# A change to a kernel

A Trainium2 kernel in raw Bass. Each change is traced through the code before it is run; then its result is given, and at the end why.

## The inputs

From the reference program:

~~~python
kernel_name = 'mk_flamingo_gated_d2_seqx_r8_64de3c'
~~~

The reference program's inputs, by name, type and shape:

~~~text
x: float32 [2, 256, 128]
ctx_1024: float32 [2, 512, 128]
g_xattn: float32 [2]
g_ffn: float32 [2]
L0_xattn_Wq: float32 [128, 128]
L0_xattn_bq: float32 [128]
L0_xattn_Wk: float32 [128, 128]
L0_xattn_bk: float32 [128]
L0_xattn_Wv: float32 [128, 128]
L0_xattn_bv: float32 [128]
L0_xattn_Wo: float32 [128, 128]
L0_xattn_bo: float32 [128]
L0_ffn_gate_w: float32 [8, 128]
L0_ffn_ln_w: float32 [128]
L0_ffn_ln_b: float32 [128]
L0_ffn_fc1s: float32 [8, 512, 128]
L0_ffn_b1s: float32 [8, 512]
L0_ffn_fc2s: float32 [8, 128, 512]
L0_ffn_b2s: float32 [8, 128]
L1_xattn_W_Q: float32 [128, 128]
L1_xattn_b_Q: float32 [128]
L1_xattn_W_K: float32 [128, 128]
L1_xattn_b_K: float32 [128]
L1_xattn_W_V: float32 [128, 128]
L1_xattn_b_V: float32 [128]
L1_xattn_W_O: float32 [128, 128]
L1_xattn_b_O: float32 [128]
L1_ffn_router_w: float32 [16, 128]
L1_ffn_gate_up_proj: float32 [16, 128, 256]
L1_ffn_down_proj: float32 [16, 128, 128]
L1_ffn_shared_gate_w: float32 [512, 128]
L1_ffn_shared_up_w: float32 [512, 128]
L1_ffn_shared_down_w: float32 [128, 512]
~~~

## The kernel

This version passes the check below. Parts that the changes do not touch are left out, as marked.

~~~python
from contextlib import ExitStack
import concourse.bass as bass
from concourse import mybir
P = 128
D = 128
NB = 2
SQ = 256
SK = 512
T = NB * SQ
NT = T // P
KC = SK // P
H = 16
DH = D // H
EPS = 1e-5
SCALE = DH ** -0.5
E0 = 8
CAP0 = T // E0
FF0 = 512
FC0 = FF0 // P
PR0 = E0 * CAP0 // P
E1 = 16
F1 = 128
WIN = 128
LAST = T - WIN
PLACES = T + WIN
WIDE = PLACES + WIN
PC1 = PLACES // P
MORE = T // WIN
SF = 512
SFC = SF // P
TERMS = [(i, j) for i in range(3) for j in range(3)]
NROW = len(TERMS) * DH
MROW = NROW
TERM_END = 64
GH = 4
NG = H // GH
UNITS = NB * NG
C_VEC = 0
V_BQ, V_BK, V_BV, V_LNW, V_LNB, V_BQ1, V_BK1, V_BV1 = range(8)
C_B1 = 8
C_GATE = C_B1 + E0 * FC0
C_ROUT = C_GATE + E0
C_END = C_ROUT + E1
K_ID = 0
K_HE = K_ID + P
K_HS = K_HE + H
K_RANK = K_HS + H
K_WSEL = K_RANK + E1
K_TRI = K_WSEL + PR0 * 3 * E0
K_IOTA = K_TRI + P
K_ONE = K_IOTA + CAP0
K_END = K_ONE + P
ALU = mybir.AluOpType
ACT = mybir.ActivationFunctionType
AX_X = mybir.AxisListType.X
# ... lines 56 to 58 left out
def build(nc, x, small, consts, selq, onerows, gates, rows, ctxT, w0, w1, fc1T, fc2, b2, shGU, shD, gateup, down, kscr, out):
    with ExitStack() as ctx:
        def sb(name, shape, dt=F32):
            return ctx.enter_context(nc.sbuf_tensor(name, shape, dt))
        def sem(name):
            return ctx.enter_context(nc.semaphore(name))
        bank = ctx.enter_context(nc.psum_tensor("bank", [P, 8, 512], F32))
# ... lines 66 to 72 left out
        w1_sb = sb("w1_sb", [P, 4, D])
# ... lines 74 to 76 left out
        shGU_sb = sb("shGU_sb", [P, 2, SF])
# ... lines 78 to 80 left out
        def vec(n):
            return small_sb[:, C_VEC + n:C_VEC + n + 1]
        arena = sb("arena", [P, 6 * NT * SK])
        def at(pos, n, pattern, dt=F32, **k):
            v = arena[:, pos:pos + n]
            return (v.bitcast(dt) if dt is not F32 else v).rearrange(pattern, **k)
        def view(n, pattern, **k):
            return at(n * NT * SK, NT * SK, pattern, **k)
        down_sb = view(0, "p (e d) -> p e d", e=E1)
        res_b = sb("res_b", [P, NT, D])
        res = [res_b, x_sb, res_b, x_sb]
        ln_in = [x_sb, res[0], res[1], res[2]]
        normed = [sb(f"normed{k}", [P, NT, D]) for k in range(2)] * 2
        normedT = [sb(f"normedT{k}", [P, NT, P]) for k in range(2)] * 2
# ... lines 95 to 98 left out
        tanhg = sb("tanhg", [P, 4])
# ... lines 100 to 108 left out
        xb_sb = sb("xb", [P, NT, D])
# ... lines 110 to 112 left out
        def late_view(at, n, pattern, dt=F32, **k):
            v = late[:, at:at + n]
            return (v.bitcast(dt) if dt is not F32 else v).rearrange(pattern, **k)
# ... lines 116 to 123 left out
        att = [sb("att", [P, NT, H, DH])] * 2
        attT = [sb("attT", [P, NT, P])] * 2
# ... lines 126 to 128 left out
        score = sb("score", [P, NT, E0])
# ... lines 130 to 184 left out
        sel1 = late_view(0, 1280, "p (i s) -> p i s", BF16, i=NT)
        sel1T = at(2 * GH * KC * SQ, PC1 * T, "p (c t) -> p c t", c=PC1)
        zT = late_view(1280, WIDE, "p s -> p s")
        sgate = va1_flat[:, 1792:2816].rearrange("p (k s) -> p k s", k=2)
# ... lines 189 to 194 left out
        iota_places = late_view(6912, PLACES, "p s -> p s")
        L = {n: sem("load_" + n) for n in ("x", "small", "const", "gates", "rows", "ctx", "selq", "w0", "w1", "fc1", "fc2",
                                           "b2", "sh", "gu", "down")}
        S = {n: sem(n) for n in (
            "half_set", "vchain", "gchain", "tanh_done", "consts_bf", "bvcol_set", "k0_ps", "v0_ps", "k0_sb", "va0_sb",
            "bias0_ps", "bias0_sb", "xb0", "xb1", "nT0_ps", "nT0_sb", "q0_ps", "q0_sb", "sc0_ps", "shift0", "probs0_sb",
            "p0T_ps", "p0T_sb", "pv0_ps", "att0", "attT0_ps", "attT0_sb", "o0_ps", "nT1_ps", "nT1_sb", "lg0_ps",
            "sh0", "ex0", "score_sb", "scT_ps", "chosenT_sb", "chosen_ps", "chosen_sb", "cum0_ps", "sel0_sb",
            "sel0T_ps", "sel0T_sb", "yn_sb", "yn_p1", "yn_r1", "yn_p2", "yn_p3", "score3_sb", "yT_ps", "yT_sb",
            "kept_ps", "kept_sb", "b2w_sb", "fc1_ps", "hid_sb", "hidg_sb", "fc2_ps", "moe0_sb", "sc_ps", "xg_sb",
            "k1_ps", "v1_ps", "bias1_ps", "k1_sb", "va1_zero", "va1_sb", "bias1_sb", "k3_sb", "kpack_zero", "qpack_zero", "kpack_in", "nT2_ps",
            "nT2_sb", "q1_ps", "q1_sb", "q3_sb", "ring_full", "ring_free", "minus_max_set", "mrow_ps", "mrow_sb", "mrow_in", "qp_ps", "qpack_sb", "kscr_out", "s1_ps",
            "probs1_sb", "pv1_ps", "outT1_sb", "attT1_ps", "attT1_sb", "o1_ps", "nT3_ps", "nT3_sb", "lg1_ps",
            "mx16_sb", "sig_e", "oh_sb", "cum1_ps", "sel1_sb", "zn_sb", "zn_p1", "zn_r1", "zn_p2", "zn_p3",
            "shg_ps", "shg_sb", "shh_sb", "shd_ps", "xs_sb", "sel1T_ps", "sel1T_sb", "zT_ps", "zT_sb", "gu_ps", "gate1_sb", "hid1_sb",
            "down_ps", "moe1T_sb", "moe1_ps", "moe1_sb", "iota_places_set", "count_ps", "starts_set", "general_set", "final_ps", "res3", "sigma_sb", "stored")}
        LN_MV = [sem(f"ln_meanvar{k}") for k in range(5)]
        LN_RS = [sem(f"ln_rstd{k}") for k in range(5)]
        RES = sem("residual")
        LN_N = sem("ln_normed")
        PACKB = [6, 2, 3, 4, 7]
        SELB = [2, 2, 3, 3, 7]
        FINB = [0, 1, 2, 3]
        SCB = [6, 7, 0, 1]
        block = ctx.enter_context(nc.Block())
        @block.sync
        def _(sp):
            sp.dma_start(x_sb[:], x).then_inc(L["x"], 16)
            sp.dma_start(const_sb[:], consts).then_inc(L["const"], 16)
            sp.dma_start(ctxT_sb[:], ctxT).then_inc(L["ctx"], 16)
            sp.dma_start(w0_sb[:], w0).then_inc(L["w0"], 16)
            sp.dma_start(w1_sb[:], w1).then_inc(L["w1"], 16)
            sp.dma_start(selq_bf[:], selq).then_inc(L["selq"], 16)
            sp.dma_start(fc1T_sb[:], fc1T).then_inc(L["fc1"], 16)
            sp.dma_start(fc2_sb[:], fc2).then_inc(L["fc2"], 16)
            sp.dma_start(shGU_sb[:], shGU).then_inc(L["sh"], 16)
            sp.dma_start(shD_sb[:], shD).then_inc(L["sh"], 16)
            sp.wait_ge(S["kpack_zero"], 1)
            sp.dma_start(kpack[MROW:MROW + 2, :, :], onerows).then_inc(S["kpack_in"], 16)
            sp.wait_ge(S["k3_sb"], 1)
            sp.dma_start(kscr, k3[:]).then_inc(S["kscr_out"], 16)
            sp.wait_ge(S["kscr_out"], 16)
            for n, (i, j) in enumerate(TERMS):
# ... lines 238 to 240 left out
            sp.dma_start(gateup_sb, gateup).then_inc(L["gu"], 16)
            for u in range(UNITS):
                b, g = divmod(u, NG)
                sp.wait_ge(S["mrow_sb"], u + 1)
                for part in range(2):
                    sp.dma_start(qpack[MROW + part:MROW + part + 1, g * GH:(g + 1) * GH, b * SQ:(b + 1) * SQ],
                                 mrow[part * GH:(part + 1) * GH, u % 2, :]).then_inc(S["mrow_in"], 16)
            sp.wait_ge(S["pv1_ps"], UNITS)
            sp.dma_start(down_sb, down).then_inc(L["down"], 16)
            for i in range(NT):
                sp.wait_ge(S["res3"], i + 1)
                sp.dma_start(out[:, i, :], res[3][:, i, :]).then_inc(S["stored"], 16)
            sp.wait_ge(S["stored"], 16 * NT)
        @block.gpsimd
        def _(pool):
# ... lines 256 to 262 left out
            def ln_rstd(k, i):
                pool.wait_ge(LN_MV[k], i + 1)
                pool.tensor_scalar(rstd[:, k, i:i + 1], meanvar[:, k, i, 1:2], EPS, None, ALU.add)\
                    .then_inc(S["gchain"], 1)
                gc[0] += 1
                pool.wait_ge(S["gchain"], gc[0])
                pool.tensor_tensor(rstd[:, k, i:i + 1], rstd[:, k, i:i + 1], minus_half[:, i:i + 1], ALU.pow)\
                    .then_inc(LN_RS[k], 1)
            gc = [0]
            def link(ins):
                gc[0] += 1
                ins.then_inc(S["gchain"], 1)
                pool.wait_ge(S["gchain"], gc[0])
            def residual_bias(l, src):
                pool.wait_ge(S["tanh_done"], 1)
                pool.wait_ge(S[f"bias{l}_sb"], 1)
                link(pool.tensor_scalar(gbias[:, l, :], bias[:, l, :], tanhg[:, l:l + 1], None, ALU.mult))
                if l:
                    pool.wait_ge(RES, (1 + 1) * NT)
                for i in range(NT):
                    pool.tensor_tensor(xb_sb[:, i, :], src[:, i, :], gbias[:, l, :], ALU.add).then_inc(S[f"xb{l}"], 1)
            for i in range(NT):
                ln_rstd(0, i)
# ... lines 286 to 296 left out
            for i in range(NT):
                pool.wait_ge(LN_RS[4], i + 1)
                pool.tensor_scalar(yn[:, i, :], normed[1][:, i, :], meanvar[:, 4, i, 0:1], rstd[:, 4, i:i + 1],
                                   ALU.subtract, ALU.mult).then_inc(S["yn_sb"], 1)
            pool.wait_ge(S["yn_p1"], 1)
            pool.tensor_tensor(ynr[:], yn[:], yn3[:, 0, :, :], ALU.subtract).then_inc(S["yn_r1"], 1)
# ... lines 303 to 316 left out
            for i in range(NT):
                if i == 0:
                    link(pool.tensor_scalar(xg[:], normed[1][:], tanhg[:, 2:3], None, ALU.mult))
                pool.tensor_tensor(xg[:, i, :], xg[:, i, :], res[0][:, i, :], ALU.add).then_inc(S["xg_sb"], 1)
            pool.wait_ge(S["kept_sb"], 1)
            pool.wait_ge(L["b2"], 16)
# ... lines 323 to 332 left out
            for i in range(NT):
                ln_rstd(3, i)
            pool.wait_ge(S["s1_ps"], UNITS * GH)
            pool.iota(iota_places, [[1, PLACES]], base=0, channel_multiplier=0,
                      allow_small_or_imprecise_dtypes=True).then_inc(S["iota_places_set"], 1)
# ... lines 338 to 347 left out
        def _(pe):
            def mm(o, lhsT, rhs, start=True, stop=True, **k):
                return pe.matmul(o, lhsT, rhs, start=start, stop=stop, **k)
# ... lines 351 to 354 left out
            def transpose(o, src, n=P):
                return pe.transpose(o, src, ident[0:n, 0:n])
            pe.wait_ge(L["const"], 16)
            for i in range(NT):
                pe.wait_ge(LN_N, 0 * NT + i + 1)
                transpose(bank[:, 4 + i, 0:P], normed[0][:, i, :]).then_inc(S["nT0_ps"], 1)
            for i in range(NT):
                pe.wait_ge(S["nT0_sb"], i + 1)
                if i >= 2:
                    pe.wait_ge(S["q0_sb"], i - 1)
                mm(bank[:, 2 + i % 2, 0:P], w0_sb[:, 0, :], normedT[0][:, i, :]).then_inc(S["q0_ps"], 1)
            pe.wait_ge(S["k0_sb"], NB)
            for i in range(NT):
# ... lines 368 to 392 left out
            for i in range(NT):
                pe.wait_ge(S["att0"], i + 1)
                transpose(bank[:, i, 0:P], att[0][:, i, :, :]).then_inc(S["attT0_ps"], 1)
            for i in range(NT):
                pe.wait_ge(S["attT0_sb"], i + 1)
                mm(bank[:, 4 + i, 0:D], attT[0][:, i, :], w0_sb[:, 3, :]).then_inc(S["o0_ps"], 1)
            for i in range(NT):
                pe.wait_ge(LN_N, 1 * NT + i + 1)
                transpose(bank[:, i, 0:P], normed[1][:, i, :]).then_inc(S["nT1_ps"], 1)
            pe.wait_ge(L["small"], 16)
            for i in range(NT):
# ... lines 404 to 412 left out
            for b in range(NB):
                mm(bank[:, b, :], w1_sb[:, 1, :], ctxT_sb[:, b * SK:(b + 1) * SK]).then_inc(S["k1_ps"], 1)
            for c in range(NB * KC):
                mm(bank[:, 2 + c // KC, (c % KC) * P:(c % KC + 1) * P], ctxT_sb[:, c * P:(c + 1) * P],
                   w1_sb[:, 2, :]).then_inc(S["v1_ps"], 1)
            mm(bank[:, 6, 0:D], bvcol[:, 1, :], w1_sb[:, 3, :], stop=False)
            mm(bank[:, 6, 0:D], const_sb[0:1, K_ONE:K_ONE + P], rows_sb[0:1, 1, :], start=False).then_inc(S["bias1_ps"], 1)
# ... lines 420 to 424 left out
            def count_before(pb, mask, n):
                for i in range(NT):
                    for k in range(i):
                        mm(bank[:, pb, i * n:(i + 1) * n], ones_bf[:], mask[:, k, :], start=k == 0, stop=False)
                    ins = mm(bank[:, pb, i * n:(i + 1) * n], tri_bf[:], mask[:, i, :], start=i == 0)
                return ins
# ... lines 431 to 482 left out
            for i in range(NT):
                pe.wait_ge(LN_N, 2 * NT + i + 1)
                transpose(bank[:, 2 + i, 0:P], normed[2][:, i, :]).then_inc(S["nT2_ps"], 1)
            for i in range(NT):
                pe.wait_ge(S["nT2_sb"], i + 1)
                mm(bank[:, SCB[i], 0:P], w1_sb[:, 0, :], normedT[2][:, i, :]).then_inc(S["q1_ps"], 1)
            pe.wait_ge(S["q1_sb"], NT)
            pe.wait_ge(S["q3_sb"], 1)
            pe.wait_ge(L["selq"], 16)
            ring = [0]
            def next_ring():
                n = ring[0]
                ring[0] += 1
                before = [k for k in range(n) if RING_BANK[k] == RING_BANK[n]]
                if not before:
                    if RING_BANK[n] == PACKB[GH]:
                        pe.wait_ge(S["qpack_sb"], H)
                elif RING[before[-1]][0] == "max":
                    pe.wait_ge(S["mrow_sb"], RING[before[-1]][1] + 1)
                else:
                    pe.wait_ge(S["ring_free"], READ[before[-1]])
                return RING_BANK[n]
            def pack_q(h):
                if h >= GH:
                    pe.wait_ge(S["qpack_sb"], h)
                for part in range(3):
                    ins = mm(bank[0:NROW, PACKB[min(h, GH)], :], selq_bf[:, part, h, :], q3[:, part, :],
                             start=part == 0, stop=part == 2)
                ins.then_inc(S["qp_ps"], 1)
            def raw_scores(u, j, qt):
                b, g = divmod(u, NG)
                h = g * GH + j
                t0 = b * SQ + qt * P
                r = next_ring()
                mm(bank[:, r, :], qpack[:, h, t0:t0 + P], kpack[:, h, b * SK:(b + 1) * SK])\
                    .then_inc(S["ring_full"], 1)
            def max_rows(u):
                r = next_ring()
                pe.wait_ge(S["minus_max_set"], u + 1)
                for qt in range(2):
                    ins = pe.transpose(bank[0:2 * GH, r, :].bitcast(BF16)[:, qt * P:(qt + 1) * P],
                                       minus_max[:, u % 2, qt, :, :], ident_bf[:])
                ins.then_inc(S["mrow_ps"], 1)
            def scores(u, j):
# ... lines 527 to 529 left out
                if n >= 2:
                    pe.wait_ge(S["probs1_sb"], n - 1)
                if j == 0:
                    pe.wait_ge(S["mrow_in"], 32 * (u + 1))
# ... lines 534 to 538 left out
            def weighted(u, kc):
                b, g = divmod(u, NG)
                if kc == 0:
                    pe.wait_ge(S["probs1_sb"], (u + 1) * GH)
                    if u >= 1:
                        pe.wait_ge(S["outT1_sb"], u)
                for j in range(GH):
                    ins = mm(bank[32 * j:32 * j + 32, 6, 0:SQ], va1[:, b * KC + kc, g * GH + j, :],
                             probs1[:, (u % 2) * GH + j, kc, :], start=kc == 0, stop=kc == KC - 1)
                if kc == KC - 1:
                    ins.then_inc(S["pv1_ps"], 1)
            def out_rows(u):
                pe.wait_ge(S["outT1_sb"], u + 1)
                r = next_ring()
                for qt in range(2):
                    ins = transpose(bank[:, r, qt * P:(qt + 1) * P], outT1[:, u % 2, qt * P:(qt + 1) * P])
                ins.then_inc(S["ring_full"], 1)
            pack_q(0)
            pack_q(1)
            pe.wait_ge(S["kpack_in"], 16 * (len(TERMS) + 1))
            for s in range(UNITS + 5):
                for j in range(GH):
                    if s < min(UNITS, NG):
                        pe.wait_ge(S["qpack_sb"], s * GH + j + 1)
                    if s < UNITS:
                        raw_scores(s, j, 0)
                    if 0 <= s - 2 < UNITS:
                        scores(s - 2, j)
                    if s < UNITS:
                        raw_scores(s, j, 1)
                    if j == max_slot(s) and 0 <= s - 1 < UNITS:
                        max_rows(s - 1)
                    if j == 2 and 0 <= s - 4 < UNITS:
                        out_rows(s - 4)
                    if s * GH + j + 2 < H:
                        pack_q(s * GH + j + 2)
                    if 0 <= s - 3 < UNITS:
                        for kc in ((), (0,), (1, 2), (3,))[j]:
                            weighted(s - 3, kc)
            pe.wait_ge(S["ring_free"], READ[-1])
            for i in range(NT):
                transpose(bank[:, 2 + i, 0:P], att[1][:, i, :, :]).then_inc(S["attT1_ps"], 1)
            for i in range(NT):
                pe.wait_ge(S["attT1_sb"], i + 1)
                mm(bank[:, SCB[i], 0:D], attT[1][:, i, :], w1_sb[:, 3, :]).then_inc(S["o1_ps"], 1)
            for i in range(NT):
                pe.wait_ge(LN_N, 3 * NT + i + 1)
                transpose(bank[:, 2 + i, 0:P], normed[3][:, i, :]).then_inc(S["nT3_ps"], 1)
            for i in range(NT):
                pe.wait_ge(S["nT3_sb"], i + 1)
                mm(bank[:, 6, i * E1:(i + 1) * E1], normedT[3][:, i, :], small_sb[:, C_ROUT:C_ROUT + E1])\
                    .then_inc(S["lg1_ps"], 1)
            pe.wait_ge(L["sh"], 32)
            first = []
            def load_starts(n):
                pe.wait_ge(S["starts_set"], 1)
                for e in range(len(first), min(len(first) + n, E1)):
                    first.append(pe.value_load(starts_int[0:1, e:e + 1], min_val=0, max_val=PLACES))
            for f in range(SFC):
                if f >= 2:
                    pe.wait_ge(S["shh_sb"], f - 1)
                for k in range(2):
                    ins = mm(bank[:, 2 + 2 * (f % 2) + k, :], shGU_sb[:, k, f * P:(f + 1) * P], normedT[3][:])
                    if (f, k) == (0, 0):
                        pe.wait_ge(S["oh_sb"], 1)
                        for i in range(NT):
                            cnt = mm(bank[:, 6, NT * E1:(NT + 1) * E1], ones_bf[:], oh[:, i, :],
                                     start=i == 0, stop=i == NT - 1)
                        cnt.then_inc(S["count_ps"], 1)
                        count_before(7, oh, E1).then_inc(S["cum1_ps"], 1)
                ins.then_inc(S["shg_ps"], 1)
                if f:
                    load_starts((4, 3, 2)[f - 1])
            def no_window(at_bank):
                for w, n in ((0, T), (1, WIDE - T)):
                    mm(bank[:, at_bank + w, 0:n], zeros_bf[:], selq_bf[:].rearrange("p k h r -> p (k h r)")[:, 0:n])
            pe.wait_ge(S["shh_sb"], SFC - 1)
            for i in range(NT):
                pe.wait_ge(S["sel1_sb"], i + 1)
                for c in range(PC1):
                    ins = pe.transpose(bank[:, SELB[c], :].bitcast(BF16)[:, (c % 2) * T + i * P:(c % 2) * T + (i + 1) * P],
                                       sel1[:, i, c * P:(c + 1) * P], ident_bf[:])
                ins.then_inc(S["sel1T_ps"], 1)
            no_window(0)
# ... lines 623 to 636 left out
            def shared_down(i):
                for f in range(SFC):
                    ins = mm(bank[:, 6, i * P:(i + 1) * P], shh[:, f, i * P:(i + 1) * P], shD_sb[:, f, :],
                             start=f == 0, stop=f == SFC - 1)
                return ins
# ... lines 642 to 646 left out
            def gate_up(e, at):
                for k, o in ((0, gate_ps), (1, up_ps)):
                    ins = mm(o[:, bass.ds(at, WIN)], gateup_sb[:, e, k * F1:(k + 1) * F1], zT[:, bass.ds(at, WIN)])
                return ins
            def project(e, at):
                return mm(down_ps[:, bass.ds(at, WIN)], down_sb[:, e, :], hid1[:, bass.ds(at, WIN)])
            def general(one):
                for e in range(E1):
                    for k in range(MORE):
                        n = e * MORE + k
                        one(e, pe.value_load(general_int[0:1, n:n + 1], min_val=0, max_val=PLACES))
# ... lines 658 to 665 left out
            gate_up(E1 - 1, first[E1 - 1]).then_inc(S["gu_ps"], 1)
            pe.wait_ge(L["sh"], 32)
            pe.wait_ge(S["sel1T_sb"], PC1)
            no_window(2)
# ... lines 670 to 691 left out
        def _(act):
            act.wait_ge(L["gates"], 16)
            act.activation(tanhg[:], gates_sb[:], ACT.Tanh).then_inc(S["tanh_done"], 1)
            def copies(ps, sbs, dst, src):
                for i in range(NT):
                    act.wait_ge(S[ps], i + 1)
                    act.copy(dst(i), src(i)).then_inc(S[sbs], 1)
            act.wait_ge(L["small"], 16)
            copies("nT0_ps", "nT0_sb", lambda i: normedT[0][:, i, :], lambda i: bank[:, 4 + i, 0:P])
# ... lines 701 to 703 left out
            for i in range(NT):
                act.wait_ge(S["shift0"], i + 1)
                act.activation(probs0[:, i, :], shifted[:, i, :], ACT.Exp, scale=SCALE).then_inc(S["probs0_sb"], 1)
                if i == 0:
                    act.wait_ge(S["bias0_ps"], 1)
                    act.copy(bias[:, 0, :], bank[:, 0, 0:D]).then_inc(S["bias0_sb"], 1)
            copies("p0T_ps", "p0T_sb", lambda i: probs0T[:, i, :], lambda i: bank[:, i, :])
            copies("attT0_ps", "attT0_sb", lambda i: attT[0][:, i, :], lambda i: bank[:, i, 0:P])
# ... lines 712 to 723 left out
            act.wait_ge(S["bias1_ps"], 1)
            act.copy(bias[:, 1, :], bank[:, 6, 0:D]).then_inc(S["bias1_sb"], 1)
            act.wait_ge(S["yn_sb"], NT)
            act.copy(yn3[:, 0, :, :], yn[:]).then_inc(S["yn_p1"], 1)
            act.wait_ge(S["yn_r1"], 1)
            act.copy(yn3[:, 1, :, :], ynr[:]).then_inc(S["yn_p2"], 1)
            act.wait_ge(S["sel0T_ps"], NT)
            for c in range(PR0):
                act.copy(sel0T[:, c, :], bank[:, c, 0:T // 2].bitcast(BF16)).then_inc(S["sel0T_sb"], 1)
            for c in range(PR0):
                act.wait_ge(S["hid_sb"], c + 1)
                act.activation(hidg[:, c, :, :, :], hid[:, c, :, :, :], ACT.Gelu_apprx_tanh).then_inc(S["hidg_sb"], 1)
            copies("nT2_ps", "nT2_sb", lambda i: normedT[2][:, i, :], lambda i: bank[:, 2 + i, 0:P])
            for i in range(NT):
                act.wait_ge(S["q1_ps"], i + 1)
                act.activation(q1[:, i * P:(i + 1) * P], bank[:, SCB[i], 0:P], ACT.Identity, bias=vec(V_BQ1))\
                    .then_inc(S["q1_sb"], 1)
            act.wait_ge(S["qpack_zero"], 1)
            def pack(h):
                act.wait_ge(S["qp_ps"], h + 1)
                act.copy(qpack[0:NROW, h, :], bank[0:NROW, PACKB[min(h, GH)], :]).then_inc(S["qpack_sb"], 1)
            act.activation(sig[:, 0, :], gates_sb[:], ACT.Exp)
            pack(0)
            pack(1)
            for s in range(UNITS + 5):
                for j in range(GH):
                    if j == 0 and 0 <= s - 4 < UNITS:
                        u = s - 4
                        act.wait_ge(S["pv1_ps"], u + 1)
                        if u >= 2:
                            act.wait_ge(S["ring_full"], OUT_ITEM[u - 2])
                        act.copy(outT1[:, u % 2, :], bank[:, 6, 0:SQ]).then_inc(S["outT1_sb"], 1)
                    if 0 <= s - 2 < UNITS:
                        n = (s - 2) * GH + j
                        act.wait_ge(S["s1_ps"], n + 1)
                        if s - 2 >= 2:
                            act.wait_ge(S["pv1_ps"], s - 3)
                        act.activation(probs1[:, n % (2 * GH), :, :],
                                       bank[:, 2 + 2 * (n % 2):4 + 2 * (n % 2), :], ACT.Exp, scale=SCALE)\
                            .then_inc(S["probs1_sb"], 1)
                    if j == max_slot(s) and 0 <= s - 1 < UNITS:
                        u = s - 1
                        act.wait_ge(S["mrow_ps"], u + 1)
                        if u >= 2:
                            act.wait_ge(S["mrow_in"], 32 * (u - 1))
                        act.copy(mrow[:, u % 2, :], bank[0:2 * GH, RING_BANK[RING.index(("max", u))], :].bitcast(BF16)[:, 0:SQ]).then_inc(S["mrow_sb"], 1)
                    if s * GH + j + 2 < H:
                        pack(s * GH + j + 2)
            copies("attT1_ps", "attT1_sb", lambda i: attT[1][:, i, :], lambda i: bank[:, 2 + i, 0:P])
            copies("nT3_ps", "nT3_sb", lambda i: normedT[3][:, i, :], lambda i: bank[:, 2 + i, 0:P])
            act.wait_ge(S["mx16_sb"], 1)
            act.activation(sig[:, 0, :], mx16[:], ACT.Exp, scale=-1.0).then_inc(S["sig_e"], 1)
            for f in range(SFC):
                act.wait_ge(S["shg_ps"], f + 1)
                if f >= 2:
                    act.wait_ge(S["shh_sb"], f - 1)
                act.activation(sgate[:, f % 2, :], bank[:, 2 + 2 * (f % 2), :], ACT.Silu).then_inc(S["shg_sb"], 1)
                if f == 0:
                    act.wait_ge(S["zn_sb"], NT)
                    act.copy(zn3[:, 0, :, :], zn[:]).then_inc(S["zn_p1"], 1)
                if f == 1:
                    act.wait_ge(S["zn_r1"], 1)
                    act.copy(zn3[:, 1, :, :], znr[:]).then_inc(S["zn_p2"], 1)
            act.wait_ge(S["sel1T_ps"], NT)
            for c in reversed(range(PC1)):
                act.copy(sel1T[:, c, :], bank[:, SELB[c], :].bitcast(BF16)[:, (c % 2) * T:(c % 2 + 1) * T])\
                    .then_inc(S["sel1T_sb"], 1)
            for w, n in ((0, T), (1, PLACES - T)):
                act.wait_ge(S["zT_ps"], w + 1)
                act.copy(zT[:, w * T:w * T + n], bank[:, 6 + w, 0:n]).then_inc(S["zT_sb"], 1)
            act.wait_ge(S["gu_ps"], 1)
            act.activation(gate1, bank[:, 0:2, :].rearrange("p b n -> p (b n)")[:, 0:WIDE], ACT.Silu)\
                .then_inc(S["gate1_sb"], 1)
            act.wait_ge(S["down_ps"], 1)
            act.copy(moe1T, bank[:, 2:4, :].rearrange("p b n -> p (b n)")[:, 0:PLACES]).then_inc(S["moe1T_sb"], 1)
            act.wait_ge(S["moe1_ps"], 1)
            act.copy(moe1, bank[:, 4:6, :].rearrange("p b n -> p (b n)")[:, 0:PLACES]).then_inc(S["moe1_sb"], 1)
        @block.vector
        def _(dve):
            chain = [0]
            def link(ins):
                chain[0] += 1
                ins.then_inc(S["vchain"], 1)
                dve.wait_ge(S["vchain"], chain[0])
            def ln_stats(k, i, src):
                link(dve.bn_stats(stats[:, k, i, :], src))
                dve.bn_aggr(meanvar[:, k, i, :], stats[:, k, i, :]).then_inc(LN_MV[k], 1)
            def ln_apply(k, i):
                dve.wait_ge(LN_RS[k], i + 1)
                dve.tensor_scalar(normed[k][:, i, :], ln_in[k][:, i, :], meanvar[:, k, i, 0:1], rstd[:, k, i:i + 1],
                                  ALU.subtract, ALU.mult).then_inc(LN_N, 1)
            dve.wait_ge(L["x"], 16)
            for i in range(NT):
# ... lines 817 to 834 left out
            def masked_v(b):
                dve.wait_ge(S["v0_ps"], (b + 1) * KC)
                for c in range(b * KC, (b + 1) * KC):
                    dve.tensor_tensor(va0[:, c, :, 0:DH],
                                      bank[:, 2 + b, (c % KC) * P:(c % KC + 1) * P].rearrange("p (h d) -> p h d", d=DH),
                                      hs.unsqueeze(2).to_broadcast([P, H, DH]), ALU.mult).then_inc(S["va0_sb"], 1)
            for i in range(NT):
                dve.wait_ge(S["sc0_ps"], i + 1)
# ... lines 843 to 853 left out
            for i in range(NT):
# ... lines 855 to 857 left out
                dve.tensor_tensor(att[0][:, i, :, :], pv[:, :, 0:DH],
                                  rden0[:, i, :].unsqueeze(2).to_broadcast([P, H, DH]), ALU.mult).then_inc(S["att0"], 1)
            for i in range(NT):
                dve.wait_ge(S["o0_ps"], i + 1)
                dve.wait_ge(S["xb0"], i + 1)
                dve.scalar_tensor_tensor(out=res[0][:, i, :], in0=bank[:, 4 + i, 0:D], scalar=tanhg[:, 0:1],
                                         in1=xb_sb[:, i, :], op0=ALU.mult, op1=ALU.add).then_inc(RES, 1)
                dve.wait_ge(RES, 0 * NT + i + 1)
                ln_stats(1, i, res[0][:, i, :])
            for i in range(NT):
                ln_apply(1, i)
            for i in range(NT):
                dve.wait_ge(LN_N, 1 * NT + i + 1)
                ln_stats(4, i, normed[1][:, i, :])
            dve.wait_ge(S["lg0_ps"], NT)
# ... lines 873 to 899 left out
            dve.wait_ge(S["yT_ps"], 1)
            dve.tensor_scalar(yT[:], bank[:, 4, :], vec(V_LNW), vec(V_LNB), ALU.mult, ALU.add).then_inc(S["yT_sb"], 1)
            dve.wait_ge(S["kept_ps"], 1)
            link(dve.tensor_tensor(keptp[:], bank[:, 5, 0:PR0 * 3 * E0].rearrange("p (c k) -> p c k", k=3 * E0),
                                   const_sb[:, K_WSEL:K_WSEL + PR0 * 3 * E0].rearrange("p (c k) -> p c k", k=3 * E0),
                                   ALU.mult))
            dve.tensor_reduce(kept[:], keptp[:], AX_X, ALU.add).then_inc(S["kept_sb"], 1)
            for c in range(PR0):
                dve.wait_ge(S["fc1_ps"], c + 1)
                dve.tensor_tensor(
                    hid[:, c, :, :, :].rearrange("p u f s -> p (u f) s"),
                    bank[:, SCB[c], :].rearrange("p (k s) -> p k s", s=CAP0),
                    small_sb[:, C_B1 + 2 * FC0 * c:C_B1 + 2 * FC0 * (c + 1)].unsqueeze(2)
                    .to_broadcast([P, 2 * FC0, CAP0]), ALU.add).then_inc(S["hid_sb"], 1)
            for c in range(PR0):
                dve.wait_ge(S["fc2_ps"], c + 1)
                dve.wait_ge(S["b2w_sb"], c + 1)
                dve.scalar_tensor_tensor(out=moe0[:, c, :], in0=bank[:, 2 + c, 0:D], scalar=kept[:, c:c + 1],
                                         in1=b2w[:, c, :], op0=ALU.mult, op1=ALU.add).then_inc(S["moe0_sb"], 1)
            for i in range(NT):
                dve.wait_ge(S["sc_ps"], i + 1)
                dve.wait_ge(S["xg_sb"], i + 1)
                dve.scalar_tensor_tensor(out=res[1][:, i, :], in0=bank[:, SCB[i], 0:D], scalar=tanhg[:, 2:3],
                                         in1=xg[:, i, :], op0=ALU.mult, op1=ALU.add).then_inc(RES, 1)
                dve.wait_ge(RES, 1 * NT + i + 1)
                ln_stats(2, i, res[1][:, i, :])
            for i in range(NT):
                ln_apply(2, i)
            dve.wait_ge(S["q1_sb"], NT)
            link(dve.tensor_copy(q3[:, 0, :], q1[:]))
            link(dve.tensor_tensor(q1r[:], q1[:], q3[:, 0, :], ALU.subtract))
            link(dve.tensor_copy(q3[:, 1, :], q1r[:]))
            dve.tensor_tensor(q3[:, 2, :], q1r[:], q3[:, 1, :], ALU.subtract).then_inc(S["q3_sb"], 1)
            high_at = {}
            def unit_max(u):
                b, g = divmod(u, NG)
                return mx1[:, b * 2:b * 2 + 2, g * GH:(g + 1) * GH]
            def max_high(u):
                dve.wait_ge(S["ring_free"], MAXED[u])
                if u >= 2:
                    dve.wait_ge(S["mrow_ps"], u - 1)
                dve.tensor_scalar(minus_max[:, u % 2, :, 0, :], unit_max(u), -1.0, None, ALU.mult).then_inc(S["vchain"], 1)
                chain[0] += 1
                high_at[u] = chain[0]
            def max_low(u):
                dve.wait_ge(S["vchain"], high_at[u])
                dve.scalar_tensor_tensor(out=minus_max[:, u % 2, :, 1, :], in0=unit_max(u), scalar=-1.0,
                                         in1=minus_max[:, u % 2, :, 0, :], op0=ALU.mult, op1=ALU.subtract)\
                    .then_inc(S["minus_max_set"], 1)
            for n, item in enumerate(RING):
                if item[0] == "max":
                    continue
                dve.wait_ge(S["ring_full"], READ[n])
                r = RING_BANK[n]
                if item[0] == "score":
                    _, u, j, qt = item
                    b, g = divmod(u, NG)
                    dve.tensor_reduce(mx1[:, b * 2 + qt, g * GH + j:g * GH + j + 1], bank[:, r, :], AX_X, ALU.max)\
                        .then_inc(S["ring_free"], 1)
                    if j == 0 and u >= 1:
                        (max_low if qt else max_high)(u - 1)
                    if (u, j, qt) == (UNITS - 1, GH - 1, 1):
                        max_high(u)
                        max_low(u)
                else:
                    u = item[1]
                    b, g = divmod(u, NG)
                    o = bank[:, r, 0:2 * P].rearrange("p (t h d) -> p t h d", t=2, d=32)
                    rd = rden1[:, b * 2:b * 2 + 2, g * GH:(g + 1) * GH]
                    link(dve.reciprocal(rd.unsqueeze(3), o[:, :, :, DH:DH + 1]))
                    dve.tensor_tensor(att[1][:, b * 2:b * 2 + 2, g * GH:(g + 1) * GH, :], o[:, :, :, 0:DH],
                                      rd.unsqueeze(3).to_broadcast([P, 2, GH, DH]), ALU.mult)\
                        .then_inc(S["ring_free"], 1)
            for i in range(NT):
                dve.wait_ge(S["o1_ps"], i + 1)
                dve.wait_ge(S["xb1"], i + 1)
                dve.scalar_tensor_tensor(out=res[2][:, i, :], in0=bank[:, SCB[i], 0:D], scalar=tanhg[:, 1:2],
                                         in1=xb_sb[:, i, :], op0=ALU.mult, op1=ALU.add).then_inc(RES, 1)
                dve.wait_ge(RES, 2 * NT + i + 1)
                ln_stats(3, i, res[2][:, i, :])
            for i in range(NT):
                ln_apply(3, i)
            dve.wait_ge(S["lg1_ps"], NT)
            lg1 = bank[:, 6, 0:NT * E1].rearrange("p (i e) -> p i e", e=E1)
            rank = const_sb[:, K_RANK:K_RANK + E1].unsqueeze(1).to_broadcast([P, NT, E1])
            dve.tensor_reduce(mx16[:], lg1, AX_X, ALU.max).then_inc(S["mx16_sb"], 1)
            dve.wait_ge(S["mx16_sb"], 1)
            link(dve.tensor_tensor(eq16[:], lg1, mx16[:].unsqueeze(2).to_broadcast([P, NT, E1]), ALU.is_equal))
            link(dve.tensor_tensor(eq16[:], eq16[:], rank, ALU.mult))
            link(dve.tensor_reduce(kmax[:], eq16[:], AX_X, ALU.max))
            dve.tensor_tensor(oh[:], eq16[:], kmax[:].unsqueeze(2).to_broadcast([P, NT, E1]), ALU.is_equal)\
                .then_inc(S["oh_sb"], 1)
            dve.wait_ge(S["sig_e"], 1)
            link(dve.tensor_scalar(sig[:, 1, :], sig[:, 0, :], 1.0, None, ALU.add))
            dve.reciprocal(sig[:, 2, :], sig[:, 1, :]).then_inc(S["sigma_sb"], 1)
            def shared_hidden(f):
                dve.wait_ge(S["shg_sb"], f + 1)
                dve.tensor_tensor(shh[:, f, :], bank[:, 3 + 2 * (f % 2), :], sgate[:, f % 2, :], ALU.mult)\
                    .then_inc(S["shh_sb"], 1)
            dve.wait_ge(S["count_ps"], 1)
            link(dve.tensor_copy(count[:], bank[:, 6, NT * E1:(NT + 1) * E1]))
            link(dve.tensor_tensor_scan(upto[:], const_sb[:, K_ONE:K_ONE + E1], count[:], 0.0, ALU.mult, ALU.add))
            link(dve.tensor_tensor(start[:], upto[:], count[:], ALU.subtract))
            link(dve.tensor_scalar(start_moved[:], start[:], float(LAST), float(WIN), ALU.is_gt, ALU.mult))
            link(dve.tensor_tensor(start[:], start[:], start_moved[:], ALU.add))
            dve.tensor_copy(starts_int[:], start[0:1, :]).then_inc(S["starts_set"], 1)
            dve.wait_ge(S["cum1_ps"], 1)
            link(dve.tensor_tensor(placed[:], bank[:, 7, 0:NT * E1].rearrange("p (i e) -> p i e", e=E1),
                                   start[:].unsqueeze(1).to_broadcast([P, NT, E1]), ALU.add))
            link(dve.tensor_tensor(placed[:], placed[:], oh[:], ALU.mult))
            link(dve.tensor_reduce(place[:], placed[:], AX_X, ALU.add))
            shared_hidden(0)
            shared_hidden(1)
# ... lines 1013 to 1018 left out
            link(dve.tensor_tensor(last_start[:], start[:], count[:], ALU.add))
            link(dve.tensor_scalar(last_start[:], last_start[:], float(-WIN), None, ALU.add))
            for k in range(MORE):
                link(dve.scalar_tensor_tensor(out=clipped[:], in0=start[0:1, :], scalar=float(k * WIN),
                                              in1=last_start[0:1, :], op0=ALU.add, op1=ALU.min))
                link(dve.tensor_tensor(general_int[0:1, k:E1 * MORE:MORE], clipped[:], start[0:1, :], ALU.max))
            link(dve.tensor_reduce(most[:], count[0:1, :], AX_X, ALU.max))
            dve.tensor_copy(most_int[:], most[:]).then_inc(S["general_set"], 1)
            dve.wait_ge(S["gate1_sb"], 1)
            dve.tensor_tensor(hid1, bank[:, 4:6, :].rearrange("p b n -> p (b n)")[:, 0:WIDE], gate1, ALU.mult)\
                .then_inc(S["hid1_sb"], 1)
            dve.wait_ge(S["shd_ps"], 1)
            for i in range(NT):
                dve.scalar_tensor_tensor(out=xs[:, i, :], in0=bank[:, 6, i * P:(i + 1) * P], scalar=tanhg[:, 3:4],
                                         in1=res[2][:, i, :], op0=ALU.mult, op1=ALU.add).then_inc(S["xs_sb"], 1)
            for i in range(NT):
                dve.wait_ge(S["final_ps"], i + 1)
                dve.wait_ge(S["xs_sb"], i + 1)
                dve.scalar_tensor_tensor(out=res[3][:, i, :], in0=bank[:, FINB[i], 0:D], scalar=tanhg[:, 3:4],
                                         in1=xs[:, i, :], op0=ALU.mult, op1=ALU.add).then_inc(S["res3"], 1)
def max_slot(s):
    return 1 if s < UNITS else 0
def ring_items():
    items = []
    for s in range(UNITS + 5):
        for j in range(GH):
            if s < UNITS:
                items += [("score", s, j, 0), ("score", s, j, 1)]
            if j == max_slot(s) and 0 <= s - 1 < UNITS:
                items.append(("max", s - 1))
            if j == 2 and 0 <= s - 4 < UNITS:
                items.append(("out", s - 4))
    return items
RING = ring_items()
PACKING = RING.index(("score", (H - 2) // GH, (H - 2) % GH, 0))
RING_BANK = [n % 2 if n < PACKING else (7, 0, 1)[(n - PACKING) % 3] for n in range(len(RING))]
READ = [sum(it[0] != "max" for it in RING[:n + 1]) for n in range(len(RING))]
MAXED = [READ[RING.index(("score", u, GH - 1, 1))] for u in range(UNITS)]
OUT_ITEM = [READ[RING.index(("out", u))] for u in range(UNITS)]
def kernel(**a):
    import numpy as np
    import concourse.bacc as bacc
    from concourse.bass_utils import run_bass_kernel_spmd as run
    a = {k: np.asarray(v) for k, v in a.items()}
    f32 = np.float32
    tiles = a["x"].reshape(NT, P, D).transpose(1, 0, 2)
    col = lambda n: a[n].reshape(D, 1)
    small = np.concatenate(
        [col("L0_xattn_bq"), col("L0_xattn_bk"), col("L0_xattn_bv"), col("L0_ffn_ln_w"), col("L0_ffn_ln_b"),
         col("L1_xattn_b_Q"), col("L1_xattn_b_K"), col("L1_xattn_b_V"),
         a["L0_ffn_b1s"].reshape(E0 * FC0, P).T, a["L0_ffn_gate_w"].T, a["L1_ffn_router_w"].T], axis=1)
    p = np.arange(P)
    heads = np.arange(H)
    wsel = np.zeros((P, PR0, 3, E0), f32)
    for c in range(PR0):
        for u in range(2):
            wsel[u * CAP0:(u + 1) * CAP0, c, :, 2 * c + u] = 1
    consts = np.concatenate(
        [np.eye(P, dtype=f32), (p[:, None] // DH == heads).astype(f32), (p[:, None] % H == heads).astype(f32),
         np.tile(np.arange(E1, 0, -1, dtype=f32), (P, 1)), wsel.reshape(P, -1),
         (p[:, None] < p[None, :]).astype(f32), np.tile(np.arange(1, CAP0 + 1, dtype=f32), (P, 1)),
# ... lines 1080 to 1086 left out
    arrays = {
        "x": tiles, "small": small, "consts": consts, "selq": selq, "onerows": np.ones((2, H, NB * SK), mybir.dt.np(BF16)),
        "gates": np.tile(np.concatenate([a["g_xattn"], a["g_ffn"]]), (P, 1)),
# ... lines 1090 to 1103 left out
    for name, v in arrays.items():
        feed[f"in_{name}"] = np.ascontiguousarray(v)
        aps[name] = nc.dram_tensor(f"in_{name}", v.shape, mybir.dt.from_np(v.dtype), kind="ExternalInput").ap()
    kscr = nc.dram_tensor("k_parts", (P, 3, NB * SK), BF16).ap()
    out = nc.dram_tensor("out", (P, NT, D), F32, kind="ExternalOutput").ap()
# ... lines 1109 to 1113 left out
~~~

## The check

Each version is built for the chip and then run in the instruction-level simulator with its race detector on. The run must end, and the outputs must be finite and agree with the reference within bounds. A version can fail by a data race, a semaphore race, a deadlock, NaN or inf, wrong values, a read of memory that it has not written, or a refusal by the build. The simulator fills memory that was never written with NaN and refuses most reads of bytes that still belong to an earlier tile. The race detector takes semaphore waits and drains, with what follows from them, as order. Queue order serves between TensorE's matmuls and transposes, except in the row-tile case below; on another engine it does not order a compute instruction's write after an earlier compute instruction's read, whatever the distance. It also counts as data races, when nothing orders them, two engines on one PSUM bank and 32-partition quadrant, reads included; two matmuls from different row tiles of one tiling mode into one bank and quadrant; and two Pool instructions in which different Q7 cores both read or both write the same 16 partitions, the cores being counted from each operand's start partition. A wait on an engine's compute instruction covers its earlier compute instructions. Most reads of SBUF or PSUM bytes last written under another tensor's name are refused, padding included.

## Change 1, to the kernel above

~~~diff
--- before.py
+++ after.py
@@ -213,6 +213,8 @@
         RES = sem("residual")
         LN_N = sem("ln_normed")
         PACKB = [6, 2, 3, 4, 7]
+        TAILT = [1, 7]
+        TAILO = [0, 6]
         SELB = [2, 2, 3, 3, 7]
         FINB = [0, 1, 2, 3]
         SCB = [6, 7, 0, 1]
@@ -575,15 +577,36 @@
                     if 0 <= s - 3 < UNITS:
                         for kc in ((), (0,), (1, 2), (3,))[j]:
                             weighted(s - 3, kc)
+                    if (s, j) == FIRST_ATT:
+                        pe.wait_ge(S["ring_free"], READ[SPARE_FROM])
+                        for i in range(2):
+                            transpose(bank[:, 1, i * P:(i + 1) * P], att[1][:, i, :, :]).then_inc(S["attT1_ps"], 1)
+                    if (s, j) == FIRST_OUT:
+                        pe.wait_ge(S["attT1_sb"], 2)
+                        for i in range(2):
+                            mm(bank[:, 1, (2 + i) * P:(3 + i) * P], attT[1][:, i, :], w1_sb[:, 3, :]).then_inc(S["o1_ps"], 1)
+                    if (s, j) == FIRST_NORM:
+                        for i in range(2):
+                            pe.wait_ge(LN_N, 3 * NT + i + 1)
+                            transpose(bank[:, 1, i * P:(i + 1) * P], normed[3][:, i, :]).then_inc(S["nT3_ps"], 1)
             pe.wait_ge(S["ring_free"], READ[-1])
-            for i in range(NT):
-                transpose(bank[:, 2 + i, 0:P], att[1][:, i, :, :]).then_inc(S["attT1_ps"], 1)
-            for i in range(NT):
+            pe.wait_ge(S["nT3_sb"], 2)
+            for i in (2, 3):
+                transpose(bank[:, TAILT[i - 2], 0:P], att[1][:, i, :, :]).then_inc(S["attT1_ps"], 1)
+            for i in (2, 3):
                 pe.wait_ge(S["attT1_sb"], i + 1)
-                mm(bank[:, SCB[i], 0:D], attT[1][:, i, :], w1_sb[:, 3, :]).then_inc(S["o1_ps"], 1)
-            for i in range(NT):
+                mm(bank[:, TAILO[i - 2], 0:D], attT[1][:, i, :], w1_sb[:, 3, :]).then_inc(S["o1_ps"], 1)
+            def shared_gate_up(f, k, tokens):
+                return mm(bank[:, 2 + 2 * (f % 2) + k, tokens], shGU_sb[:, k, f * P:(f + 1) * P],
+                          normedT[3][:].rearrange("p i t -> p (i t)")[:, tokens])
+            pe.wait_ge(L["sh"], 32)
+            pe.wait_ge(S["probs1_sb"], UNITS * GH)
+            for f in range(2):
+                for k in range(2):
+                    shared_gate_up(f, k, slice(0, SQ))
+            for i in (2, 3):
                 pe.wait_ge(LN_N, 3 * NT + i + 1)
-                transpose(bank[:, 2 + i, 0:P], normed[3][:, i, :]).then_inc(S["nT3_ps"], 1)
+                transpose(bank[:, TAILT[i - 2], 0:P], normed[3][:, i, :]).then_inc(S["nT3_ps"], 1)
             for i in range(NT):
                 pe.wait_ge(S["nT3_sb"], i + 1)
                 mm(bank[:, 6, i * E1:(i + 1) * E1], normedT[3][:, i, :], small_sb[:, C_ROUT:C_ROUT + E1])\
@@ -598,7 +621,7 @@
                 if f >= 2:
                     pe.wait_ge(S["shh_sb"], f - 1)
                 for k in range(2):
-                    ins = mm(bank[:, 2 + 2 * (f % 2) + k, :], shGU_sb[:, k, f * P:(f + 1) * P], normedT[3][:])
+                    ins = shared_gate_up(f, k, slice(SQ if f < 2 else 0, T))
                     if (f, k) == (0, 0):
                         pe.wait_ge(S["oh_sb"], 1)
                         for i in range(NT):
@@ -769,8 +792,20 @@
                         act.copy(mrow[:, u % 2, :], bank[0:2 * GH, RING_BANK[RING.index(("max", u))], :].bitcast(BF16)[:, 0:SQ]).then_inc(S["mrow_sb"], 1)
                     if s * GH + j + 2 < H:
                         pack(s * GH + j + 2)
-            copies("attT1_ps", "attT1_sb", lambda i: attT[1][:, i, :], lambda i: bank[:, 2 + i, 0:P])
-            copies("nT3_ps", "nT3_sb", lambda i: normedT[3][:, i, :], lambda i: bank[:, 2 + i, 0:P])
+                    if (s, j) == FIRST_ATT:
+                        act.wait_ge(S["attT1_ps"], 2)
+                        act.copy(attT[1][:, 0:2, :].rearrange("p i t -> p (i t)"), bank[:, 1, 0:SQ])\
+                            .then_inc(S["attT1_sb"], 2)
+                    if (s, j) == FIRST_NORM:
+                        act.wait_ge(S["nT3_ps"], 2)
+                        act.copy(normedT[3][:, 0:2, :].rearrange("p i t -> p (i t)"), bank[:, 1, 0:SQ])\
+                            .then_inc(S["nT3_sb"], 2)
+            for i in (2, 3):
+                act.wait_ge(S["attT1_ps"], i + 1)
+                act.copy(attT[1][:, i, :], bank[:, TAILT[i - 2], 0:P]).then_inc(S["attT1_sb"], 1)
+            for i in (2, 3):
+                act.wait_ge(S["nT3_ps"], i + 1)
+                act.copy(normedT[3][:, i, :], bank[:, TAILT[i - 2], 0:P]).then_inc(S["nT3_sb"], 1)
             act.wait_ge(S["mx16_sb"], 1)
             act.activation(sig[:, 0, :], mx16[:], ACT.Exp, scale=-1.0).then_inc(S["sig_e"], 1)
             for f in range(SFC):
@@ -930,6 +965,14 @@
             link(dve.tensor_tensor(q1r[:], q1[:], q3[:, 0, :], ALU.subtract))
             link(dve.tensor_copy(q3[:, 1, :], q1r[:]))
             dve.tensor_tensor(q3[:, 2, :], q1r[:], q3[:, 1, :], ALU.subtract).then_inc(S["q3_sb"], 1)
+            def residual3(i):
+                dve.wait_ge(S["o1_ps"], i + 1)
+                dve.wait_ge(S["xb1"], i + 1)
+                o = bank[:, 1, (2 + i) * P:(3 + i) * P] if i < 2 else bank[:, TAILO[i - 2], 0:D]
+                dve.scalar_tensor_tensor(out=res[2][:, i, :], in0=o, scalar=tanhg[:, 1:2],
+                                         in1=xb_sb[:, i, :], op0=ALU.mult, op1=ALU.add).then_inc(RES, 1)
+                dve.wait_ge(RES, 2 * NT + i + 1)
+                ln_stats(3, i, res[2][:, i, :])
             high_at = {}
             def unit_max(u):
                 b, g = divmod(u, NG)
@@ -970,14 +1013,15 @@
                     dve.tensor_tensor(att[1][:, b * 2:b * 2 + 2, g * GH:(g + 1) * GH, :], o[:, :, :, 0:DH],
                                       rd.unsqueeze(3).to_broadcast([P, 2, GH, DH]), ALU.mult)\
                         .then_inc(S["ring_free"], 1)
-            for i in range(NT):
-                dve.wait_ge(S["o1_ps"], i + 1)
-                dve.wait_ge(S["xb1"], i + 1)
-                dve.scalar_tensor_tensor(out=res[2][:, i, :], in0=bank[:, SCB[i], 0:D], scalar=tanhg[:, 1:2],
-                                         in1=xb_sb[:, i, :], op0=ALU.mult, op1=ALU.add).then_inc(RES, 1)
-                dve.wait_ge(RES, 2 * NT + i + 1)
-                ln_stats(3, i, res[2][:, i, :])
-            for i in range(NT):
+                    if u == NG:
+                        for i in range(2):
+                            residual3(i)
+                    if u == NG + 1:
+                        for i in range(2):
+                            ln_apply(3, i)
+            for i in (2, 3):
+                residual3(i)
+            for i in (2, 3):
                 ln_apply(3, i)
             dve.wait_ge(S["lg1_ps"], NT)
             lg1 = bank[:, 6, 0:NT * E1].rearrange("p (i e) -> p i e", e=E1)
@@ -1052,6 +1096,10 @@
 RING = ring_items()
 PACKING = RING.index(("score", (H - 2) // GH, (H - 2) % GH, 0))
 RING_BANK = [n % 2 if n < PACKING else (7, 0, 1)[(n - PACKING) % 3] for n in range(len(RING))]
+LAST_SCORE = RING.index(("score", UNITS - 1, GH - 1, 1))
+SPARE_FROM = max(n for n in range(LAST_SCORE + 1) if RING_BANK[n] == 1)
+RING_BANK[LAST_SCORE + 1:] = [(7, 0)[n % 2] for n in range(len(RING) - LAST_SCORE - 1)]
+FIRST_ATT, FIRST_OUT, FIRST_NORM = (UNITS, 1), (UNITS, 3), (UNITS + 1, 3)
 READ = [sum(it[0] != "max" for it in RING[:n + 1]) for n in range(len(RING))]
 MAXED = [READ[RING.index(("score", u, GH - 1, 1))] for u in range(UNITS)]
 OUT_ITEM = [READ[RING.index(("out", u))] for u in range(UNITS)]
~~~

### Trace

1. The hunks, in order.
- `TAILT = [1, 7]`, `TAILO = [0, 6]`: PSUM bank lists.
- TensorE loop: bank 1 takes attention transposes, output projections and norm transposes for tiles 0 and 1 at (8,1), (8,3), (9,3). The tail does tiles 2 and 3 in `TAILT`/`TAILO`, then early `shared_gate_up` into banks 2 to 5, columns 0:256.
- TensorE shared loop: f < 2 writes only columns 256:512.
- ScalarE: two wide copies out of bank 1 in the loop, each `then_inc(..., 2)`; tail copies for tiles 2 and 3.
- VectorE: `residual3(i)`; tiles 0 and 1 follow out item u = 4, their `ln_apply` follows u = 5.
- Globals: `LAST_SCORE`, `SPARE_FROM`, new `RING_BANK` tail, three slots.

2. Ring indices. UNITS = 8, NG = 4. Steps hold 8 items (s = 0), 9 (s = 1..3), 10 (s = 4..7), so s = 3 starts at 26 and s = 7 at 65. `PACKING` is ("score",3,2,0) = 31. In s = 7: scores 65..68, max6 69, scores 70, 71, out3 72, scores 73, 74. `LAST_SCORE` = 74. Then max7 75, out4 76, out5 77, out6 78, out7 79. Banks from `(7, 0, 1)[(n - 31) % 3]`: 72 is bank 1, 73 bank 7, 74 bank 0. `SPARE_FROM` = 72, which is out3. The new tail gives 75→7, 76→0, 77→7, 78→0, 79→7. `READ[72]` = 73 − 7 = 66, `READ[74]` = 68, `READ[76..79]` = 69..72.

3. `next_ring` on the new banks. max7 follows item 73 (`ring_free` 67), out4 follows 74 (68), out5 follows max7 (`mrow_sb` 8), out6 follows out4 (69), out7 follows out5 (70). Each previous reader is waited on, and no ring item uses bank 1 after 72.

4. FIRST_ATT (8,1). Is `att[1]` complete for tiles 0 and 1? These are b = 0, written by out items u = 0..3. `pe.wait_ge(S["ring_free"], READ[SPARE_FROM])` is 66, the increment on out3's multiply, which also ends VectorE's read of bank 1. ScalarE's earlier max reads of bank 1 were waited on by later ring items in that bank. ScalarE copies after `attT1_ps` 2. Its write of `attT[1]`, shared with `attT[0]`, follows TensorE's earlier reads through that same wait.

5. FIRST_OUT (8,3). `pe.wait_ge(S["attT1_sb"], 2)` ends ScalarE's read of bank 1; the semaphore steps 4 (layer 0 uses `attT0_sb`, so correctly 0) from 0 to 2, then 3, 4. Two matmuls write columns 256:384 and 384:512 with `o1_ps` 1 and 2.

6. `residual3(0)`. It sits after out4 in VectorE's stream and waits `o1_ps` ≥ 1 and `xb1` ≥ 1, then reads `bank[:, 1, (2 + i) * P:(3 + i) * P]`, columns 256:384, all 128 partitions. The matmul for i = 1 writes columns 384:512 of the same bank, all four quadrants, and increments `o1_ps` to 2. Is that second matmul ordered against the read?
- Before the read, VectorE's waits on TensorE are `ring_full` 69 (out4's transposes, issued at (8,2), before FIRST_OUT) and `o1_ps` 1. Neither covers the later matmul.
- `xb1` comes from Pool's `residual_bias`, which waits on `tanh_done`, `bias1_sb` and `RES` 8, all set before the layer-1 attention.
- In the other direction TensorE issues both matmuls with only `attT1_sb` 2 in front, nothing from VectorE.

The original loop used one bank per tile, `SCB[i]`, so a wait of i + 1 sufficed. The Trainium skill, "PSUM — Partial Sum Buffer", states that a TensorE write and a VectorE read on one bank and quadrant collide even at disjoint columns, and that guards go by bank, not address. The check counts this pair as a data race. No printed line orders the two accesses.

7. Can timing hide it? VectorE may reach the read well after the matmul ends, since out4's reciprocal and multiply come first. Between two engines the detector takes only waits and drains, with what follows from them, as order, so the pair stays unordered on every schedule.

8. FIRST_NORM (9,3). The transposes write bank 1 columns 0:256 after `LN_N` 13 and 14. `ln_apply(3, 0)` comes after both `residual3` reads on VectorE, so `LN_N` 13 covers them. ScalarE copies after `nT3_ps` 2, both transposes done. `normed[3]` is `normed1` and `normedT[3]` is `normedT1`; their layer-0 readers precede through `RES` and TensorE waits.

9. Deadlock? `ln_apply(3, 0)` follows out5 (`ring_full` 70, TensorE (9,2)) and needs `LN_RS[3]` from Pool's `ln_rstd(3, i)`, which needs `LN_MV[3]` from `residual3`. Pool lines 323 to 332 are left out, and `residual_bias(1, ...)` is not printed at a call. TensorE (9,2) needs `outT1_sb` 6 from ScalarE (9,0), which needs `pv1_ps` 6 from (8,3). At (9,3) `weighted(6, 3)` precedes the `LN_N` wait. ScalarE's FIRST_NORM copy needs only those transposes. Pool's `s1_ps` wait comes after all four `ln_rstd(3, i)` and delays only `iota`. The printed waits form no cycle.

10. Tail. Bank 1 is rewritten after `nT3_sb` 2; bank 7 after `ring_free` 72 (out7). Bank 0 last held out6, covered by 72. Bank 6 was last read by ScalarE's `outT1` copy u = 7, waited on in `out_rows(7)`. `residual3(2)` and `(3)` read banks 0 and 6, one matmul each. The norm transposes reuse banks 1 and 7 after `attT1_sb` 3 and 4. The logits into bank 6 follow `LN_N` 16, which follows `residual3(3)`.

11. Early `shared_gate_up`. Banks 2 to 5 were read by the Exp activations, closed by `probs1_sb` 32; `normedT[3]` columns 0:256 by `nT3_sb` 2. The later matmul with `start=True` on columns 256:512 clears written-bits but keeps the data in 0:256, and nothing accumulates there. `shg_ps` is on the later matmul, which completes after the earlier ones in TensorE order. Part of `scores` is left out.

12. Operands. All new matmuls write at most 256 fp32 columns in one bank; ScalarE and VectorE read one PSUM input each. An increment of 2 on a compute instruction departs from the usual 1; the Trainium skill does not say whether the build refuses it, and the verdict does not rest on it.

13. Weighing. The one fault found is in step 6: VectorE's read of bank 1 in `residual3(0)`, guarded by `o1_ps` ≥ 1, is unordered with TensorE's second FIRST_OUT matmul into the same bank and quadrants. It holds on every schedule and is met in s = 8, before the tail. The remaining places close on printed waits. The forecast is a data race on PSUM bank 1.

Verdict before the run: it fails with a data race (chance of passing: 6 in 100).

### Result

The version failed with a data race.

~~~text
PsumBankConflict: PSUM bank conflict (core 0): DVE READ(bank) and the earlier PE WRITE(bank) both use PSUM bank 1, partitions 0-31, and nothing orders them: the earlier instruction is PE instruction #584 and engine DVE is only synchronized with PE instructions through #583.
Prior Instruction I-1120 :  PE Matmult out=[dt.float32@bank_set+896:[[4096, 128], [1, 128]]] in=[dt.float32@w1_sb_set+384:[[512, 128], [1, 128]], dt.float32@attT_set+128:[[512, 128], [1, 128]]] start_tensor_calc=True stop_tensor_calc=True tile_size=(128, 128) tile_position=(0, 0)  update:S[o1_ps]++1
Current Instruction I-5932 : DVE TensorScalarPtr wait:S[xb1]>=1 out=[dt.float32@res_b_set:[[512, 128], [1, 128]]] in=[dt.float32@bank_set+768:[[4096, 128], [1, 128]], dt.float32@tanhg_set+1:[[4, 128], [1, 1]], dt.float32@xb_set:[[512, 128], [1, 128]]] op0=AluOpType.mult reverse0=False op1=AluOpType.add reverse1=False apply_transpose=False is_tensor_scalar_addr=False is_scalar_tensor_tensor=True is_tensor_tensor_scan=False negate_second_output=False  update:S[residual]++1
~~~

## Trying a fix

Step 6 of the trace found it: the read at `bank_set+768` is bank 1, columns 256:384, in `residual3(0)`. PE #584 writes `bank_set+896`, columns 384:512, and VectorE is synchronized only through #583, the first matmul. The repair makes tile 0's wait count both `o1_ps` increments.

~~~diff
--- before.py
+++ after.py
@@ -967,5 +967,5 @@
             dve.tensor_tensor(q3[:, 2, :], q1r[:], q3[:, 1, :], ALU.subtract).then_inc(S["q3_sb"], 1)
             def residual3(i):
-                dve.wait_ge(S["o1_ps"], i + 1)
+                dve.wait_ge(S["o1_ps"], max(i + 1, 2))
                 dve.wait_ge(S["xb1"], i + 1)
                 o = bank[:, 1, (2 + i) * P:(3 + i) * P] if i < 2 else bank[:, TAILO[i - 2], 0:D]
~~~

Tile 0 now waits for `o1_ps` 2, so both matmuls precede the read of bank 1; tiles 1 to 3 keep their counts. The second matmul needs only `attT1_sb` 2, already needed by the first, so no cycle arises. Increment 3 follows the first two in TensorE order. The tail uses separate banks, and the norm transposes wait on `LN_N` 13. A fault hidden behind this one, likely in left-out lines, is the remaining risk. Chance of passing: 87 in 100.

The patched version passed the check.

The run confirms the cure in the simulator; the patched version was not run on a chip. `max(i + 1, 2)` cures the fault with real order: tile 0's read follows both writes to bank 1, and tiles 1 to 3 keep their counts. It gives up only the possible overlap of `residual3(0)` with the second matmul. The printed code shows no other place to mend.

## Why change 1 failed

The deciding rule is in the check's description and in the Trainium skill, "PSUM — Partial Sum Buffer": accesses by two engines to one bank and quadrant must be ordered, even at disjoint columns. Before the change, one bank per tile, `SCB[i]`, made a wait of `i + 1` enough. A chip would be harmed too if the read overlaps the write: that page states a `PSUM_COLLISION` error and mostly wrong data for the reader.

The trace in hindsight. Step 6 decided it. Step 5 holds a muddled fragment, "the semaphore steps 4": `attT1_sb` starts at 0 and goes to 2, 3, 4, as the rest of that sentence says. The ring indices of step 2 recount correctly (31, 72, 74; `READ` 66, 68, 69 to 72).

Steps 9 and 11 rested partly on left-out Pool lines and `scores`, and step 8's "precede through `RES` and TensorE waits" quoted no line. Step 9's "delays only `iota`" is too narrow: a wait in Pool's stream also holds back whatever Pool issues after `iota`, and those lines are left out. The patched version keeps those places and the increments of 2, so the build accepts them and the simulator finds no deadlock or race there. Step 12's bound of 256 columns holds for the added matmuls only: the rewritten call `shared_gate_up(f, k, slice(SQ if f < 2 else 0, T))` still writes 512 columns for f >= 2, which fills one bank as before.

To carry over. When a change packs several matmul outputs that each had their own PSUM bank into one bank, recheck every reader's wait. Each TensorE write into that bank and quadrant must be ordered before the read or after it, not only the write of the columns that are read.
